# A change to a kernel

A Trainium2 kernel in raw Bass. Each change is traced through the code before it is run; then its result is given, and at the end why.

## The inputs

From the reference program:

~~~python
kernel_name = 'mk_decoder_preln_d2_seqx_r8_749c0c'
~~~

The reference program's inputs, by name, type and shape:

~~~text
x: float32 [4, 256, 256]
ctx_2048: float32 [4, 256, 256]
mask_BxS2_ik0: int32 [4, 256]
L0_attn_Wq: float32 [256, 32, 64]
L0_attn_bq: float32 [32, 64]
L0_attn_Wk: float32 [256, 8, 64]
L0_attn_bk: float32 [8, 64]
L0_attn_Wv: float32 [256, 8, 64]
L0_attn_bv: float32 [8, 64]
L0_attn_Wo: float32 [32, 64, 256]
L0_attn_bo: float32 [256]
L0_attn_sinks: float32 [32]
L0_xattn_Wq: float32 [256, 256]
L0_xattn_bq: float32 [256]
L0_xattn_Wk: float32 [256, 256]
L0_xattn_bk: float32 [256]
L0_xattn_Wv: float32 [256, 256]
L0_xattn_bv: float32 [256]
L0_xattn_Wo: float32 [256, 256]
L0_xattn_bo: float32 [256]
L0_xattn_ln_gamma: float32 [256]
L0_xattn_ln_beta: float32 [256]
L0_xattn_residual_scale: float32 []
L0_ffn_router_weight: float32 [8, 256]
L0_ffn_gate_up_proj: float32 [8, 352, 256]
L0_ffn_down_proj: float32 [8, 256, 176]
L0_ffn_sh_gate_w: float32 [704, 256]
L0_ffn_sh_up_w: float32 [704, 256]
L0_ffn_sh_down_w: float32 [256, 704]
L0_ffn_shared_gate_w: float32 [1, 256]
L1_attn_wq: float32 [2048, 256]
L1_attn_bq: float32 [2048]
L1_attn_wk: float32 [2048, 256]
L1_attn_bk: float32 [2048]
L1_attn_wv: float32 [2048, 256]
L1_attn_bv: float32 [2048]
L1_attn_wo: float32 [256, 2048]
L1_attn_bo: float32 [256]
L1_attn_ln_g: float32 [256]
L1_attn_ln_b: float32 [256]
L1_xattn_Wh: float32 [2, 128, 128]
L1_xattn_wg_w: float32 [256, 256]
L1_xattn_wo_w: float32 [256, 256]
L1_xattn_gn_gamma: float32 [256]
L1_xattn_gn_beta: float32 [256]
L1_ffn_W_q: float32 [256, 128]
L1_ffn_keys: float32 [2, 64, 64]
L1_ffn_down_embed: float32 [512, 256]
L1_ffn_up_embed: float32 [512, 256]
L1_ffn_gate_w: float32 [256, 1024]
L1_ffn_up_w: float32 [256, 1024]
L1_ffn_down_w: float32 [1024, 256]
~~~

## The kernel

This version passes the check below. Parts that the changes do not touch are left out, as marked.

~~~python
from contextlib import ExitStack
import numpy as np
import concourse.bass as bass
import concourse.mybir as mybir
from concourse.alu_op_type import AluOpType as ALU
F32 = mybir.dt.float32
F32R = mybir.dt.float32r
BF16 = mybir.dt.bfloat16
U32 = mybir.dt.uint32
ACT = mybir.ActivationFunctionType
AX = mybir.AxisListType
P = 128
B, S, D = 4, 256, 256
T = B * S
NT = T // P
KD = D // P
NC = 512
# ... lines 18 to 44 left out
class Kernel:
# ... lines 46 to 58 left out
    def place(self, ctx, *groups, side=None):
        for group in groups:
            self.arrived[group] = self.nc.alloc_semaphore(name=group + "_arrived")
# ... lines 62 to 69 left out
    def wait(self, eng, group):
        eng.wait_ge(self.arrived[group], 16 * len(AHEAD[group]))
    def sb(self, ctx, name, shape, dt=F32):
        return ctx.enter_context(self.nc.sbuf_tensor("sb_" + name, shape, dt))
    def ps(self, ctx, name, n=NC):
        return ctx.enter_context(self.nc.psum_tensor(name, [P, n], F32))
    def sem(self, name):
        s = self.nc.alloc_semaphore(name=name)
        self.sems.append(s)
        return s
# ... lines 80 to 83 left out
def spread(column, *dims):
# ... lines 85 to 90 left out
def low_of(nc, out, x, high):
    return nc.vector.tensor_tensor(out, x, high, ALU.subtract)
# ... lines 93 to 129 left out
def inverse_root(nc, pool, k, done, rstd_ready, turn, eps=LN_EPS, halves=range(2)):
# ... lines 131 to 136 left out
def turn_rows(nc, pe, k, banks, xn_ready, base, turned):
    per = NC // P
    for h in range(NH2):
        for t in range(per):
            pe.wait_ge(xn_ready, base + h * per + t + 1)
            for d in range(KD):
                last = nc.tensor.transpose(banks[d * NH2 + h][:, t * P:(t + 1) * P],
                                           k.xn[:, h * per + t, d * P:(d + 1) * P], k.tile["ident"][:, :])
        last.then_inc(turned, 1)
def attention_0(nc, k, src):
    with ExitStack() as ctx:
        sb = lambda name, shape, dt=F32: k.sb(ctx, "a0_" + name, shape, dt)
# ... lines 149 to 152 left out
        ws = [parts(f"w{i}", [P, A0_NQ]) for i in range(2)]
# ... lines 154 to 173 left out
        PT = [k.xn[:, 2 * h:2 * h + 2, :].rearrange("p c q -> p (c q)") for h in range(A0_R)]
# ... lines 175 to 178 left out
        sem = lambda name: k.sem("a0_" + name)
# ... lines 180 to 182 left out
        proj, roped, summed, k_summed = sem("proj"), sem("roped"), sem("summed"), sem("k_summed")
# ... lines 184 to 189 left out
        w_high, w_split, wo_high, wo_split = sem("w_high"), sem("w_split"), sem("wo_high"), sem("wo_split")
# ... lines 191 to 248 left out
        def _(pool):
# ... lines 250 to 254 left out
            def w_low(G, par):
                low(w_high, G + 1, w[par][:, 0:A0_NQ], [g[:, :] for g in ws[par]], w_split)
# ... lines 257 to 270 left out
            def normalise(G, par, b, h):
                pool.wait_ge(rec_ready, G * (2 * NB) + (2 * b + h // 2 + 1))
                part = Pm[b % 2][:, h, :, 0:S]
# ... lines 274 to 318 left out
        def _(act):
# ... lines 320 to 339 left out
            def exps(G, b, h):
# ... lines 341 to 347 left out
                for qt in range(2):
                    out = nc.scalar.activation(Pm[b % 2][:, h, qt, 0:S + 1], nS[:, h, qt, 0:S + 1], ACT.Exp,
                                               bias=nm[b % 2][:, h, qt:qt + 1], scale=-1.0,
# ... lines 351 to 392 left out
        def _(dve):
# ... lines 394 to 401 left out
            def rope(n, tt, bias, even, free, free_at):
# ... lines 403 to 406 left out
                row = lambda tab: tab[:, :].rearrange("p (o s) -> p o s", o=1).to_broadcast([P, 2, S])
# ... lines 408 to 644 left out
def norm_and_turn(nc, k, ctx, tag, banks, eps=LN_EPS, split=False, whole=True):
    sem = lambda name: k.sem(f"{tag}_{name}")
# ... lines 647 to 658 left out
    def part(tile, j):
# ... lines 660 to 683 left out
def cross_attention_0(nc, k, src):
    with ExitStack() as ctx:
        sb = lambda name, shape, dt=F32: k.sb(ctx, "x0_" + name, shape, dt)
# ... lines 687 to 698 left out
        PT = [sb(f"PT{i}", [P, 2, 2, S]) for i in range(X0_RING)]
# ... lines 700 to 708 left out
        sem = lambda name: k.sem("x0_" + name)
# ... lines 710 to 719 left out
        stated, rooted, mid, summed = sem("stated"), sem("rooted"), sem("mid"), sem("summed")
# ... lines 721 to 747 left out
        def _(act):
            k.wait(act, "x0")
            for m in range(KD):
                for half in range(NH2):
                    act.wait_ge(keyed, 2 * m + half + 1)
                    nc.scalar.activation(kT[:, m, half * NC:(half + 1) * NC], front[2 * m + half], ACT.Identity,
                                         bias=cols[:, 2 + m:3 + m]).then_inc(k_out, 1)
            on_scalar(act)
            def queries_out(b):
# ... lines 757 to 761 left out
                for e in range(2):
                    for m in range(KD):
                        out = nc.scalar.activation(qz[b % 2][:, e, m, :], half_of(pc, m), ACT.Identity,
                                                   bias=qbias[:, e, m:m + 1], scale=hmask[:, e:e + 1])
# ... lines 766 to 795 left out
        def _(dve):
# ... lines 797 to 815 left out
            def clip(n):
                b = quad(n // 2)[0]
                dve.wait_ge(probs, n + 1)
                for kt in range(2):
                    part = PT[n % X0_RING][:, :, kt, :]
# ... lines 821 to 877 left out
        def _(pe):
# ... lines 879 to 915 left out
            def scores(Q):
# ... lines 917 to 921 left out
                for kt in range(2):
                    for r in range(X0_ROWS):
                        strip = slice(r * X0_SLOT, (r + 1) * X0_SLOT)
                        at = (r % 2) * NC + kt * S
# ... lines 926 to 1001 left out
WT = 3 * D
def experts_0(nc, k, src):
    with ExitStack() as ctx:
        sb = lambda name, shape, dt=F32: k.sb(ctx, "m0_" + name, shape, dt)
        rw, iota = k.tile["m0_rw"], k.tile["m0_iota"]
        lg = sb("lg", [P, NT, M0_E + 1])
        top = sb("top", [P, NT, 8])
        at = sb("at", [P, NT, 8], U32)
        atf = sb("atf", [P, NT, 2])
# ... lines 1011 to 1031 left out
        sem = lambda name: k.sem("m0_" + name)
# ... lines 1033 to 1046 left out
        PAIRS = (M0_TILES - 3) // 2
# ... lines 1048 to 1127 left out
        def _(dve):
# ... lines 1129 to 1134 left out
            def h_low(n, par):
                for h in range(2):
                    dve.wait_ge(h_high, 2 * n + h + 1)
                    half = slice(h * NC, (h + 1) * NC)
                    low_of(nc, hs[par][1][:, half], hT[h][:, :], hs[par][0][:, half]).then_inc(h_split, 1)
# ... lines 1140 to 1142 left out
            k.wait(dve, "m0")
# ... lines 1144 to 1147 left out
            for t in range(NT):
                nc.vector.max(top[:, t, :], lg[:, t, 0:M0_E]).then_inc(routed, 1)
            for t in range(NT):
                dve.wait_ge(routed, t + 1)
                nc.vector.max_index(at[:, t, :], top[:, t, :], lg[:, t, 0:M0_E]).then_inc(lg_ready, 1)
            dve.wait_ge(lg_ready, 1 + NT)
            nc.vector.tensor_tensor(gap[:, :, 0:1], top[:, :, 1:2], top[:, :, 0:1], ALU.subtract)
            nc.vector.tensor_scalar(gap[:, :, 1:2], lg[:, :, M0_E:M0_E + 1], -1.0, None, ALU.mult).then_inc(gates, 1)
            nc.vector.tensor_copy(atf[:, :, :], at[:, :, 0:2]).then_inc(comb_ready, 1)
# ... lines 1157 to 1162 left out
            nc.vector.tensor_scalar(eg[:, :, :], eg[:, :, :], 1.0, None, ALU.add).then_inc(comb_ready, 1)
            dve.wait_ge(comb_ready, 4)
            nc.vector.reciprocal(share[:, :, 0:2], eg[:, :, :]).then_inc(comb_ready, 1)
            dve.wait_ge(comb_ready, 5)
            nc.vector.tensor_scalar(eg[:, :, 0:1], eg[:, :, 0:1], 1.0, None, ALU.subtract).then_inc(comb_ready, 1)
            dve.wait_ge(comb_ready, 6)
            nc.vector.tensor_tensor(share[:, :, 2:3], eg[:, :, 0:1], share[:, :, 0:1], ALU.mult).then_inc(comb_ready, 1)
# ... lines 1170 to 1177 left out
            nc.vector.tensor_tensor(comb[:, :, 0:M0_E], hot[:, :, 0, :], hot[:, :, 1, :], ALU.add).then_inc(comb_ready, 1)
            def times_up(n, par):
                for h in range(2):
# ... lines 1181 to 1183 left out
                    nc.vector.tensor_tensor(hu[h][:, :], sg[h][:, :], pu[h][:, :], ALU.mult).then_inc(up_done, 1)
            def times_combine(n, par):
                dve.wait_ge(cw_in[par], arrivals(n, par, 0))
                for h in range(2):
# ... lines 1188 to 1190 left out
                    nc.vector.tensor_tensor(hT[h][:, :], hu[h][:, :], cw[par][:, h * NC:(h + 1) * NC],
                                            ALU.mult).then_inc(h_ready, 1)
# ... lines 1193 to 1201 left out
            for a in range(4):
                nc.vector.tensor_tensor(k.x[:, 2 * a:2 * a + 2, :], acc[a][:, :].rearrange("p (t n) -> p t n", t=2),
                                        k.x[:, 2 * a:2 * a + 2, :], ALU.add).then_inc(added, 1)
            dve.wait_ge(added, 4)
        @block.tensor
        def _(pe):
            k.wait(pe, "m0")
# ... lines 1209 to 1227 left out
            def down(n, par, last=False):
                pe.wait_ge(dn_split, n + 1)
                for h in range(2):
                    pe.wait_ge(h_split, 2 * n + h + 1)
                    for t in range(h * NT // 2, (h + 1) * NT // 2):
                        out = split_product(nc, acc[t // 2][:, (t % 2) * D:(t % 2 + 1) * D],
                                            [g[:, t * P:(t + 1) * P] for g in hs[par]], [g[:, :] for g in dns[par]],
                                            start=False, stop=last, skip_group_check=True)
                out.then_inc(down_done, 1)
# ... lines 1237 to 1264 left out
def attention_1(nc, k, src):
    with ExitStack() as ctx:
        sb = lambda name, shape, dt=F32: k.sb(ctx, "a1_" + name, shape, dt)
# ... lines 1268 to 1272 left out
        ws = [parts(f"w{i}", [P, 2 * KD * P]) for i in range(2)]
# ... lines 1274 to 1287 left out
        PT = [sb(f"PT{i}", [P, 3, P]) for i in range(2)]
# ... lines 1289 to 1297 left out
        sem = lambda name: k.sem("a1_" + name)
        gate = sem("gate")
        w_in, wo_in, wv_in = [sem("w_in0"), sem("w_in1")], [sem("wo_in0"), sem("wo_in1")], sem("wv_in")
        w_high, w_split, wo_high, wo_split, wv_high, wv_split = (sem("w_high"), sem("w_split"), sem("wo_high"),
# ... lines 1302 to 1318 left out
        def after(H, b, lag):
# ... lines 1320 to 1324 left out
        def exists(H, b, lag, first, drain):
            return not ((first and b < lag) or (drain and b >= lag))
# ... lines 1327 to 1330 left out
        def w_arrived(eng, H, par):
            if isinstance(H, int):
                assert H >= 2
                eng.wait_ge(w_in[par], 16 * (H // 2))
            else:
                eng.wait_ge(w_in[par], H * 8 - 8 * par)
        def wo_arrived(eng, H, par):
            if not isinstance(H, int):
                eng.wait_ge(wo_in[par], H * 8 + 8 * par)
            elif H >= 1:
                eng.wait_ge(wo_in[par], 16 * (H // 2) + 16 * par)
        CHUNKS = {1: {0: (0, 1), 1: (2, 3), 2: (4,), 3: (5,)},
                  0: {0: (0, 1), 1: (2, 3), 2: (6,), 3: (7,)}}
        def chunks(par, b, last, drain):
            return () if last or drain else CHUNKS[par][b]
# ... lines 1346 to 1363 left out
        def _(pool):
# ... lines 1365 to 1367 left out
            def low(counter, n, whole, part, done, by=1):
                pool.wait_ge(counter, n)
                nc.gpsimd.tensor_tensor(part[1][:, :], whole, part[0][:, :], ALU.subtract).then_inc(done, by)
            def w_low(X, par):
                low(w_high, X + 1, w[par][:, 0:2 * KD * P], ws[par], w_split)
            def wo_low(X, par):
                low(wo_high, X + 1, wo[par][:, 0:D], wos[par], wo_split)
            def project(X, par, cc=range(4)):
                for c in cc:
                    pool.wait_ge(roped, X * 4 + (c + 1))
                    dst, half = (qT, kT)[c // 2][par], c % 2
                    nc.gpsimd.tensor_tensor(dst[:, half * NC:(half + 1) * NC],
                                            t1[c % 2][:, :, :].rearrange("p b s -> p (b s)"),
                                            t2[c % 2][:, :, :].rearrange("p b s -> p (b s)"),
                                            ALU.add).then_inc(chunk, 1)
            def step(H, par, first=False, last=False, drain=False):
                if drain or last:
# ... lines 1385 to 1389 left out
                if more(H, 2):
                    w_low(H + 2, par)
                wo_low(H + 1, 1 - par)
            w_low(0, 0)
            low(wv_high, 2, wv[:, :], wvs, wv_split, 2)
            w_low(1, 1)
# ... lines 1396 to 1399 left out
        def _(act):
            def w_to_high(X, par):
                if isinstance(X, int) and X < 2:
                    k.wait(act, "a1")
                else:
                    w_arrived(act, X, par)
                    act.wait_ge(proj, (X - 2) * 6 + 4)
                high_of(nc, ws[par][0][:, :], w[par][:, 0:2 * KD * P]).then_inc(w_high, 1)
# ... lines 1408 to 1419 left out
            def swap(X, par, c):
                n, kind = c % 2, c // 2
                act.wait_ge(proj, filled(X, c))
                if not before(X, c, 2):
                    act.wait_ge(chunk, X * 4 + (c - 1))
                bias = w[par][:, A1_W - 2 + kind:A1_W - 1 + kind]
                lo, hi = slice(0, 64), slice(64, 128)
                for a, b in ((lo, hi), (hi, lo)):
                    out = nc.scalar.activation(t2[n][a, :, :].rearrange("p b s -> p (b s)"), pp[n][b, :], ACT.Identity,
                                               bias=bias[b])
                out.then_inc(swapped, 1)
            def step(H, par, first=False, last=False, drain=False):
                for b in range(A1_U if not drain else 1):
                    cc = chunks(par, b, last, drain)
                    if exists(H, b, 1, first, drain):
                        h, u, _ = after(H, b, 1)
# ... lines 1436 to 1438 left out
                    if not drain:
# ... lines 1440 to 1442 left out
                        nc.scalar.activation(Pm[b % 2][:, 0:P], nS[b % 2][:, 0:P], ACT.Exp,
                                             bias=nm[b % 2][:, 0:1], scale=-1.0, accum_out=den[b][:, 0:1])
                        nc.scalar.activation(Pm[b % 2][:, P:3 * P], nS[b % 2][:, P:3 * P], ACT.Exp,
                                             bias=nm[b % 2][:, 1:2], scale=-1.0, accum_out=den[b][:, 1:2])\
                            .then_inc(probs, 1)
                    if not drain and not last:
# ... lines 1449 to 1458 left out
                    if exists(H, b, 1, first, drain):
                        h, u, _ = after(H, b, 1)
# ... lines 1461 to 1468 left out
        def _(dve):
            for half in range(2):
                row_stats(nc, dve, k, k.x, ln, 0, half)
            k.wait(dve, "a1")
# ... lines 1473 to 1479 left out
            for i, j in enumerate((0, 2, 1, 3)):
                dve.wait_ge(x_high, i + 1)
                low_of(nc, part_of(k.xs[1], j), turn_banks[j][:, :], part_of(k.xs[0], j)).then_inc(xT_ready, 1)
            def base_tile(t):
                nc.vector.tensor_tensor(k.x[:, t, :], k.x[:, t, :], rows[:, 2, :], ALU.add).then_inc(based, 1)
                dve.wait_ge(based, NT + 2 * t + 1)
                nc.vector.tensor_tensor(k.x[:, t, :], k.x[:, t, :], hn[:, t, :], ALU.add).then_inc(based, 1)
            def rope(X, par, c):
                n, kind = c % 2, c // 2
                bias = w[par][:, A1_W - 2 + kind:A1_W - 1 + kind]
                dve.wait_ge(swapped, X * 4 + (c + 1))
                table = lambda i: cs[:, 2 * kind + i:2 * kind + i + 1, :].to_broadcast([P, 2, S])
                nc.vector.scalar_tensor_tensor(out=t1[n][:, :, :], in0=pp[n][:, :].rearrange("p (b s) -> p b s", b=2),
                                               scalar=bias, in1=table(0), op0=ALU.add, op1=ALU.mult)
                nc.vector.tensor_tensor(t2[n][:, :, :], t2[n][:, :, :], table(1), ALU.mult).then_inc(roped, 1)
            def maxima(H, b):
# ... lines 1496 to 1498 left out
                dve.sem_inc(gate, 1)
                nc.vector.tensor_tensor_reduce(nS[b % 2][:, 0:P], pS[b % 2][:, 0:P], cmask[:, 0:P], -1.0, 3.0e38,
                                               ALU.add, ALU.min, nm[b % 2][:, 0:1])
                nc.vector.tensor_tensor_reduce(nS[b % 2][:, P:3 * P], pS[b % 2][:, P:3 * P], cmask[:, P:3 * P], -1.0,
                                               3.0e38, ALU.add, ALU.min, nm[b % 2][:, 1:2]).then_inc(maxed, 1)
            def values(X, c):
                dve.wait_ge(proj, filled(X, c))
                n = c - 4
                if not (isinstance(X, int) and X < 2):
                    dve.wait_ge(weighed, (X * A1_U + (n - 3)) if c < 6 else (X * A1_U + (n - 7)))
                first = (X if c < 6 else X - 1) * P
                bias = bv[:, first:first + 2 * P] if isinstance(X, int) else bv[:, bass.ds(first, 2 * P)]
                nc.vector.tensor_tensor(v[:, :, 2 * n:2 * n + 2, :],
                                        pp[c % 2][:, :].rearrange("p (t h n) -> p h t n", t=2, h=2),
                                        bias.rearrange("p (h o n) -> p h o n", h=2, o=1).to_broadcast([P, 2, 2, P]),
                                        ALU.add).then_inc(v_ready, 1)
            def invert(H, u):
# ... lines 1516 to 1518 left out
                nc.vector.reciprocal(rec[u][:, :], den[u][:, :]).then_inc(rec_ready, 1)
            def add_y(H, u):
# ... lines 1521 to 1524 left out
                for c in range(2):
                    out = nc.vector.scalar_tensor_tensor(out=k.x[:, 2 * u + c, :], in0=pY[:, c * D:(c + 1) * D],
                                                         scalar=rec[u][:, c:c + 1], in1=k.x[:, 2 * u + c, :],
                                                         op0=ALU.mult, op1=ALU.add)
                out.then_inc(added, 1)
            def low_OT(H, u):
                dve.wait_ge(OT_high, H * A1_U + (u + 1))
                low_of(nc, OT[u % 2][1][:, :], pO[u % 2][:, 0:2 * P], OT[u % 2][0][:, :]).then_inc(OT_ready, 1)
            def step(H, par, first=False, last=False, drain=False):
                ready = []
                for b in range(A1_U if not drain else 2):
                    cc = chunks(par, b, last, drain)
                    if not drain:
                        maxima(H, b)
                    if exists(H, b, 2, first, drain):
                        h, u, _ = after(H, b, 2)
# ... lines 1541 to 1548 left out
                    if exists(H, b, 1, first, drain):
                        h, u, _ = after(H, b, 1)
                        invert(h, u)
                    if exists(H, b, 2, first, drain):
                        h, u, _ = after(H, b, 2)
# ... lines 1554 to 1565 left out
        def _(pe):
            k.wait(pe, "a1")
            turn_rows(nc, pe, k, turn_banks, xn_ready, 0, turned)
            def chunk_of(X, par, c):
                if c < 2:
                    if not before(X, c, 2):
                        pe.wait_ge(v_ready, X * 2 + (c - 1))
                else:
                    pe.wait_ge(roped, X * 4 + (c - 1 if c < 6 else c - 3))
                if c == 0:
                    pe.wait_ge(w_split, X + 1)
                if c == 4:
                    pe.wait_ge(wv_split, X + 2)
                if c < 4:
                    for d in range(KD):
                        off = ((c // 2) * KD + d) * P
                        out = split_product(nc, pp[c % 2][:, :], [g[:, off:off + P] for g in ws[par]],
# ... lines 1583 to 1629 left out
            def step(H, par, first=False, last=False, drain=False):
                for b in range(A1_U if not drain else 2):
                    cc = chunks(par, b, last, drain)
                    if not drain:
                        scores(H, par, b)
                    if exists(H, b, 1, first, drain):
                        h, u, _ = after(H, b, 1)
# ... lines 1637 to 1639 left out
                    if exists(H, b, 2, first, drain):
                        h, u, x = after(H, b, 2)
                        project_out(h, par ^ x, u)
                    if exists(H, b, 1, first, drain):
                        h, u, x = after(H, b, 1)
# ... lines 1645 to 1654 left out
def retention_1(nc, k, src):
    with ExitStack() as ctx:
        sb = lambda name, shape, dt=F32: k.sb(ctx, "x1_" + name, shape, dt)
# ... lines 1658 to 1670 left out
        sem = lambda name: k.sem("x1_" + name)
        on_vector, on_gpsimd, on_tensor, on_scalar, (ln, rstd_ready, _, _) = \
# ... lines 1673 to 1686 left out
        def _(act):
# ... lines 1688 to 1703 left out
            for g in range(4):
                move(12 + g, W[:, 2 * g:2 * g + 2, :], ACT.Relu)
# ... lines 1706 to 1714 left out
        def _(dve):
            on_vector(dve)
            k.wait(dve, "x1")
            for h in range(X1_H):
                dve.wait_ge(scored, h + 1)
                nc.vector.tensor_tensor(raw[:, h, :], bb[h][:, 0:3 * P], decay[:, h, :], ALU.mult).then_inc(raw_ready, 1)
                dve.wait_ge(raw_ready, 2 * h + 1)
                nc.vector.scalar_tensor_tensor(out=A[:, h, 0:3 * P], in0=raw[:, h, :], scalar=-1.0, in1=raw[:, h, :],
                                               op0=ALU.mult, op1=ALU.max).then_inc(raw_ready, 1)
# ... lines 1724 to 1726 left out
            for t in range(NT):
                nc.vector.tensor_tensor(Wg[:, t, :], W[:, t, :], rows[:, 0, :], ALU.mult).then_inc(shaped, 1)
                nc.vector.tensor_tensor(Wb[:, t, :], W[:, t, :], rows[:, 1, :], ALU.mult).then_inc(shaped, 1)
# ... lines 1730 to 1736 left out
            for g in range(4):
                dve.wait_ge(projected, g + 1)
                nc.vector.tensor_tensor(k.x[:, 2 * g:2 * g + 2, :], ba[g][:, :].rearrange("p (t n) -> p t n", t=2),
                                        k.x[:, 2 * g:2 * g + 2, :], ALU.add).then_inc(added, 1)
            dve.wait_ge(added, 4)
        @block.tensor
        def _(pe):
            k.wait(pe, "x1")
            k.wait(pe, "ctx")
# ... lines 1746 to 1808 left out
F1_GT, F1_ET = 1024 // P, 512 // P
F1_KEYS, F1_TOP, F1_E, F1_R = 64, 8, 512, 64
def memory_1(nc, k, src):
    with ExitStack() as ctx:
        sb = lambda name, shape, dt=F32: k.sb(ctx, "f1_" + name, shape, dt)
        wq, keys, iota = k.tile["f1_wq"], k.tile["f1_keys"], k.tile["f1_iota"]
        QI = sb("QI", [F1_R, T, 2])
        R = sb("R", [P, 2, NT, F1_KEYS])
        top = sb("top", [P, 2, NT, F1_TOP])
        at = sb("at", [P, 2, NT, F1_TOP], U32)
        atf = sb("atf", [P, 2, NT, F1_TOP])
# ... lines 1820 to 1839 stand in the diff
        parts = lambda name, shape: [sb(f"{name}_{part}", shape, F32R) for part in ("high", "low")]
        ws = [parts(f"w{i}", [P, WT]) for i in range(2)]
        wqs = parts("wq", [P, KD * P])
        hT = [sb(f"hT{h}", [P, NC]) for h in range(2)]
        hs = [parts(f"h{i}", [P, T]) for i in range(2)]
        pg = [k.ps(ctx, f"f1_pg{i}") for i in range(2)]
        pu = [k.ps(ctx, f"f1_pu{i}") for i in range(2)]
        acc = [k.ps(ctx, f"f1_acc{i}") for i in range(4)]
        sem = lambda name: k.sem("f1_" + name)
        on_vector, on_gpsimd, on_tensor, on_scalar, lows_on_vector, x_split = \
            norm_and_turn(nc, k, ctx, "f1", [pg[0], pg[1], pu[0], pu[1]], split=True, whole=False)
# ... lines 1851 to 1868 stand in the diff
        block = ctx.enter_context(nc.Block())
        @block.sync
        def _(sp):
            for n in range(3, TILES):
                sp.wait_ge(dn_split, n - 2)
                sp.dma_start(w[n % 3][:, :], src["f1_w"][n]).then_inc(w_in[n % 3], 16)
        @block.gpsimd
        def _(pool):
# ... lines 1877 to 1909 stand in the diff
                if n >= 3:
                    act.wait_ge(w_in[n % 3], 16 * (n // 3))
                if n >= 2:
                    act.wait_ge(gated, 2 * n - 2)
                high_of(nc, ws[n % 2][0][:, columns(n)], w[n % 3][:, columns(n)]).then_inc(w_high, 1)
            def down_to_high(n):
# ... lines 1916 to 1932 stand in the diff
            on_scalar(act)
            for s in range(2):
# ... lines 1935 to 1945 stand in the diff
                    i = 2 * n + h
                    act.wait_ge(gated, i + 1)
                    if i >= 2:
                        act.wait_ge(h_ready, i - 1)
                    nc.scalar.activation(sg[h][:, :], pg[h][:, :], ACT.Silu).then_inc(silu_done, 1)
                down_to_high(n)
# ... lines 1952 to 1964 stand in the diff
            k.wait(dve, "f1")
            done = [0]
            def link(ins, wait=True):
                done[0] += 1
                ins.then_inc(step_done, 1)
# ... lines 1970 to 1981 stand in the diff
                    dve.wait_ge(silu_done, i + 1)
                    if n >= 1:
                        dve.wait_ge(h_split, i - 1)
                    nc.vector.tensor_tensor(hT[h][:, :], sg[h][:, :], pu[h][:, :], ALU.mult).then_inc(h_ready, 1)
                dve.wait_ge(dn_high, n + 1)
                low_of(nc, ws[n % 2][1][:, DOWN], w[n % 3][:, DOWN], ws[n % 2][0][:, DOWN]).then_inc(dn_split, 1)
                between(1)
                for h in range(2):
                    dve.wait_ge(h_high, 2 * n + h + 1)
                    half = slice(h * NC, (h + 1) * NC)
                    low_of(nc, hs[n % 2][1][:, half], hT[h][:, :], hs[n % 2][0][:, half]).then_inc(h_split, 1)
                between(2)
            def top_keys(j):
                for a in range(2):
                    out = nc.vector.max(top[:, a, j, :], R[:, a, j, :])
                link(out)
                for a in range(2):
# ... lines 1999 to 2075 stand in the diff
            out.then_inc(R_ready, 1)
            dve.wait_ge(R_ready, 1)
            for j in range(NT):
# ... lines 2079 to 2096 stand in the diff
                                        k.x[:, 2 * a:2 * a + 2, :], ALU.add).then_inc(added, 1)
            dve.wait_ge(added, 4)
        @block.tensor
        def _(pe):
            k.wait(pe, "f1")
            on_tensor(pe)
            pe.wait_ge(wq_split, 1)
            for s in range(2):
                for half in range(NH2):
                    pe.wait_ge(x_split, 2 * half + 2)
# ... lines 2107 to 2112 left out
            def gate_up(n):
                pe.wait_ge(w_split, n + 1)
                for h in range(2):
                    if n >= 1:
                        pe.wait_ge(h_ready, 2 * n + h - 1)
                    for bank, off in ((pg[h], 0), (pu[h], D)):
                        if off and n >= F1_GT:
                            continue
                        for d in range(KD):
                            out = split_product(nc, bank[:, :], [g[:, off + d * P:off + (d + 1) * P] for g in ws[n % 2]],
                                                [x[:, d, h * NC:(h + 1) * NC] for x in k.xs],
# ... lines 2124 to 2132 stand in the diff
                                                      PW[:, 4 * h + t, e * P:(e + 1) * P], k.tile["ident"][:, :])
                    out.then_inc(gated, 1)
            def down(n):
                for h in range(2):
                    if h == 0:
                        pe.wait_ge(dn_split, n + 1)
                    pe.wait_ge(h_split, 2 * n + h + 1)
                    for t in range(h * NT // 2, (h + 1) * NT // 2):
                        out = split_product(nc, acc[t // 2][:, (t % 2) * D:(t % 2 + 1) * D],
                                            [g[:, t * P:(t + 1) * P] for g in hs[n % 2]],
                                            [g[:, 2 * D:3 * D] for g in ws[n % 2]],
                                            start=False, stop=(n == TILES - 1), skip_group_check=True)
                out.then_inc(down_done, 1)
            pe.wait_ge(QI_ready, 4)
            for a in range(2):
                for j in range(NT):
                    rows_n = QI[:, a * NC + j * (P // 2):a * NC + (j + 1) * (P // 2), :].rearrange("r t s -> r (t s)")
                    out = nc.tensor.matmul(acc[a][:, j * F1_KEYS:(j + 1) * F1_KEYS], rows_n, keys[:, a, :],
# ... lines 2151 to 2157 left out
            for n in range(1, TILES):
                gate_up(n)
                down(n - 1)
            down(TILES - 1)
def program(nc, src, out):
    with ExitStack() as ctx:
# ... lines 2164 to 2166 left out
        k.place(first_layer, "a0", "x0", "m0", side="right")
        attention_0(nc, k, src)
        k.place(ctx, "a1", "x1", "f1")
# ... lines 2170 to 2177 left out
def layouts(a):
# ... lines 2179 to 2184 left out
    scale = A0_D ** -0.25
    c, s = (np.cos(ang) * scale).T, (np.sin(ang) * scale).T
# ... lines 2187 to 2189 left out
    far = np.abs(i[:, None] - i[None, :]) > A0_WIN
    out["a0_mask"] = np.where(far, MASKED, 0.0).astype(f).reshape(2, P, S).transpose(1, 0, 2).copy()
# ... lines 2192 to 2221 left out
    down = np.concatenate([a["L0_ffn_down_proj"].transpose(0, 2, 1).reshape(-1, D), a["L0_ffn_sh_down_w"].T])
# ... lines 2223 to 2225 left out
    out["m0_dn"] = np.concatenate([down, fill]).reshape(M0_TILES, P, D)
# ... lines 2227 to 2233 left out
    for scale in (P ** -0.5, 1.0):
        tabs += [np.concatenate([c, c]) * scale, np.concatenate([-s, s]) * scale]
# ... lines 2236 to 2252 left out
    ex = np.arange(S)[None, :] - np.arange(S)[:, None]
    dec = np.where(ex[None] <= 0, gam[:, None, None] ** ex[None], 0.0)
# ... lines 2255 to 2259 left out
    out["f1_iota"] = np.broadcast_to(np.arange(F1_E, dtype=f), (P, F1_E))
# ... lines 2261 to 2277 left out
~~~

## The check

Each version is built for the chip and then run in the instruction-level simulator with its race detector on. The run must end, and the outputs must be finite and agree with the reference within bounds. A version can fail by a data race, a semaphore race, a deadlock, NaN or inf, wrong values, a read of memory that it has not written, or a refusal by the build. The simulator fills memory that was never written with NaN and refuses most reads of bytes that still belong to an earlier tile.

## Change 1, to the kernel above

~~~diff
--- before.py
+++ after.py
@@ -1820,20 +1820,21 @@
         rank = sb("rank", [P, NT, F1_TOP, F1_TOP])
         best = sb("best", [P, NT, F1_TOP])
         place = sb("place", [P, NT, F1_TOP], U32)
-        row_col = sb("row_col", [P, 2, NT, F1_TOP], U32)
-        row_colf = sb("row_colf", [P, 2, NT, F1_TOP])
-        sel = sb("sel", [P, 2, NT, F1_TOP, F1_TOP])
-        key = sb("key", [P, 2, NT, F1_TOP])
-        expert = sb("expert", [P, NT, F1_TOP])
-        nexpert = sb("nexpert", [P, NT, F1_TOP])
-        ex = sb("ex", [P, NT, F1_TOP])
-        nex = sb("nex", [P, NT, F1_TOP])
-        tot = sb("tot", [P, NT, 2])
+        row = sb("row", [P, NT, F1_TOP], U32)
+        rowf = sb("rowf", [P, NT, F1_TOP])
+        pairs = sb("pairs", [P, NT, F1_TOP, F1_TOP])
+        in_row = sb("in_row", [P, NT, F1_TOP])
+        in_key = sb("in_key", [P, NT, F1_TOP])
+        below = sb("below", [P, NT, F1_TOP])
+        e_top = sb("e_top", [P, 2, NT, F1_TOP])
+        e_first = sb("e_first", [P, NT, F1_TOP])
+        e_second = sb("e_second", [P, NT, F1_KEYS])
+        row_w = sb("row_w", [P, NT, F1_TOP])
+        beyond = sb("beyond", [P, NT, F1_TOP])
+        tot = sb("tot", [P, NT, 3])
+        rank_of = sb("rank_of", [P, NT, F1_KEYS])
+        hit = sb("hit", [P, NT, F1_KEYS])
         PW = sb("PW", [P, NT, F1_E])
-        hotv = [sb(f"hotv{i}", [P, F1_E]) for i in range(3)]
-        hotp = [sb(f"hotp{i}", [P, F1_E]) for i in range(2)]
-        far = sb("far", [P, F1_E])
-        hota = [sb(f"hota{i}", [P, F1_E]) for i in range(3)]
         zeros = sb("zeros", [P, NC], BF16)
         w = [k.tile[f"f1_w{i}"] for i in range(3)]
         sg = [sb(f"sg{i}", [P, NC]) for i in range(2)]
@@ -1851,18 +1852,29 @@
         zero_set = sem("zero_set")
         w_in = [sem(f"w_in{i}") for i in range(3)]
         queried, QI_ready, routed, R_ready = sem("queried"), sem("QI_ready"), sem("routed"), sem("R_ready")
-        step_done, best_ready, ex_ready, mix_ready = sem("step_done"), sem("best_ready"), sem("ex_ready"), sem("mix_ready")
-        built, pool_step, pool_built = sem("built"), sem("pool_step"), sem("pool_built")
+        step_done, spreads_ready, ex_ready = sem("step_done"), sem("spreads_ready"), sem("ex_ready")
+        kept = sem("kept")
+        built, pool_built = sem("built"), sem("pool_built")
         wq_high, wq_split, w_high, w_split, h_high, h_split = (sem("wq_high"), sem("wq_split"), sem("w_high"),
                                                                sem("w_split"), sem("h_high"), sem("h_split"))
         dn_high, dn_split = sem("dn_high"), sem("dn_split")
-        far_ready, hot_ready, hot_used = sem("far_ready"), sem("hot_ready"), sem("hot_used")
         gated, silu_done, h_ready, down_done, added = (sem("gated"), sem("silu_done"), sem("h_ready"),
                                                        sem("down_done"), sem("added"))
         TILES = F1_GT + F1_ET
-        EXP_AT, ACT_SHARE = 1, 3
-        CUTS, SHARES = (0, 2, 4, 6), 6
-        DVE_TILES, POOL_TILES, ACT_TILES = (0, 1, 2, 3, 4), (7,), (5, 6)
+        EXP_AT = 1
+        PAIRS = NT // 2
+        POOL_PAIRS = (2, 3)
+        by_first = lambda x: x.rearrange("p t (a o) -> p t a o", o=1).to_broadcast([P, NT, F1_TOP, F1_TOP])
+        by_second = lambda x: x.rearrange("p t (o b) -> p t o b", o=1).to_broadcast([P, NT, F1_TOP, F1_TOP])
+        def grid(eng, part, pair):
+            n = 2
+            own = slice(2 * pair, 2 * pair + 2)
+            out = PW[:, own, :].rearrange("p t (a b) -> p t a b", a=F1_TOP)
+            along = lambda x: x[:, own, :].rearrange("p t (o b) -> p t o b", o=1).to_broadcast([P, n, F1_TOP, F1_KEYS])
+            down = lambda x: x[:, own, :].rearrange("p t (a o) -> p t a o", o=1).to_broadcast([P, n, F1_TOP, F1_KEYS])
+            if part == 0:
+                return eng.tensor_tensor(out, along(rank_of), down(below), ALU.is_gt)
+            return eng.tensor_tensor(out, out, along(e_second) if part == 1 else down(e_first), ALU.mult)
         def columns(n):
             return slice(0, 2 * D) if n < F1_GT else slice(0, D)
         DOWN = slice(2 * D, 3 * D)
@@ -1877,33 +1889,16 @@
             nc.gpsimd.memset(zeros[:, :], 0.0).then_inc(zero_set, 1)
             on_gpsimd(pool)
             k.wait(pool, "f1")
-            pool.wait_ge(mix_ready, 1)
-            def sum_of_scalars(i):
-                j, c = ACT_TILES[i // F1_TOP], i % F1_TOP
-                pool.wait_ge(hot_ready, i + 1)
-                if c == 0:
-                    nc.gpsimd.tensor_copy(PW[:, j, :], hota[i % 3][:, :]).then_inc(hot_used, 1)
-                else:
-                    pool.wait_ge(hot_used, i)
-                    nc.gpsimd.tensor_tensor(PW[:, j, :], PW[:, j, :], hota[i % 3][:, :], ALU.add).then_inc(hot_used, 1)
-            n = 0
-            of_scalar = 0
-            for j in POOL_TILES:
-                for c in range(F1_TOP):
-                    out = PW[:, j, :] if c == 0 else hotp[c % 2][:, :]
-                    nc.gpsimd.tensor_scalar(out, iota[:, :], expert[:, j, c:c + 1], ex[:, j, c:c + 1],
-                                            ALU.is_equal, ALU.mult).then_inc(pool_step, 1)
-                    n += 1
-                    if c:
-                        pool.wait_ge(pool_step, n)
-                        nc.gpsimd.tensor_tensor(PW[:, j, :], PW[:, j, :], hotp[c % 2][:, :], ALU.add)\
-                            .then_inc(pool_step, 1)
-                        n += 1
-                        pool.wait_ge(pool_step, n)
-                    for _ in range(len(ACT_TILES)):
-                        sum_of_scalars(of_scalar)
-                        of_scalar += 1
-            pool.sem_inc(pool_built, 1)
+            for n in range(TILES):
+                pool.wait_ge(w_high, n + 1)
+                nc.gpsimd.tensor_tensor(ws[n % 2][1][:, columns(n)], w[n % 3][:, columns(n)], ws[n % 2][0][:, columns(n)],
+                                        ALU.subtract).then_inc(w_split, 1)
+                if n in (6, 7):
+                    pair = POOL_PAIRS[n - 6]
+                    pool.wait_ge(kept, n - 5)
+                    for part in (1, 2):
+                        grid(nc.gpsimd, part, pair).then_inc(pool_built, 1)
+                        pool.wait_ge(pool_built, 2 * (n - 6) + part)
         @block.scalar
         def _(act):
             def w_to_high(n):
@@ -1916,17 +1911,6 @@
                 if n >= 2:
                     act.wait_ge(down_done, n - 1)
                 high_of(nc, ws[n % 2][0][:, DOWN], w[n % 3][:, DOWN]).then_inc(dn_high, 1)
-            def spread_on_scalar(i):
-                j, c = ACT_TILES[i // F1_TOP], i % F1_TOP
-                if i:
-                    act.wait_ge(hot_ready, i)
-                nc.scalar.activation(far[:, :], iota[:, :], ACT.Abs, bias=nexpert[:, j, c:c + 1])\
-                    .then_inc(far_ready, 1)
-                act.wait_ge(far_ready, i + 1)
-                if i >= 3:
-                    act.wait_ge(hot_used, i - 2)
-                nc.scalar.activation(hota[i % 3][:, :], far[:, :], ACT.Relu, bias=ex[:, j, c:c + 1],
-                                     scale=nex[:, j, c:c + 1]).then_inc(hot_ready, 1)
             k.wait(act, "f1")
             high_of(nc, wqs[0][:, :], wq[:, :, :].rearrange("p d n -> p (d n)")).then_inc(wq_high, 1)
             w_to_high(0)
@@ -1935,11 +1919,12 @@
                 for half in range(NH2):
                     act.wait_ge(queried, 2 * s + half + 1)
                     nc.scalar.copy(QI[:, half * NC:(half + 1) * NC, s], acc[2 * s + half][0:F1_R, :]).then_inc(QI_ready, 1)
-            spread = 0
             for n in range(TILES):
                 if n == EXP_AT:
-                    act.wait_ge(best_ready, 1)
-                    nc.scalar.activation(ex[:, :, :], ex[:, :, :], ACT.Exp).then_inc(ex_ready, 1)
+                    act.wait_ge(spreads_ready, 1)
+                    nc.scalar.activation(e_top[:, :, :, :], e_top[:, :, :, :], ACT.Exp)
+                    nc.scalar.activation(e_first[:, :, :], e_first[:, :, :], ACT.Exp)
+                    nc.scalar.activation(e_second[:, :, :], e_second[:, :, :], ACT.Exp).then_inc(ex_ready, 1)
                 if n + 1 < TILES:
                     w_to_high(n + 1)
                 for h in range(2):
@@ -1952,13 +1937,6 @@
                 for h in range(2):
                     act.wait_ge(h_ready, 2 * n + h + 1)
                     high_of(nc, hs[n % 2][0][:, h * NC:(h + 1) * NC], hT[h][:, :]).then_inc(h_high, 1)
-                if n > EXP_AT and n < F1_GT:
-                    if spread == 0:
-                        act.wait_ge(mix_ready, 1)
-                    for _ in range(ACT_SHARE):
-                        if spread < len(ACT_TILES) * F1_TOP:
-                            spread_on_scalar(spread)
-                            spread += 1
         @block.vector
         def _(dve):
             on_vector(dve)
@@ -1970,12 +1948,7 @@
                 if wait:
                     dve.wait_ge(step_done, done[0])
                 return done[0]
-            def w_low(n):
-                dve.wait_ge(w_high, n + 1)
-                low_of(nc, ws[n % 2][1][:, columns(n)], w[n % 3][:, columns(n)], ws[n % 2][0][:, columns(n)]).then_inc(w_split, 1)
             def tile_of(n, between=lambda part: None):
-                if n + 1 < TILES:
-                    w_low(n + 1)
                 between(0)
                 for h in range(2):
                     i = 2 * n + h
@@ -1999,77 +1972,96 @@
                     out = nc.vector.max_index(at[:, a, j, :], top[:, a, j, :], R[:, a, j, :])
                 out.then_inc(step_done, 1)
                 done[0] += 1
-            by_first = lambda x: x[:, :, :].rearrange("p t (a o) -> p t a o", o=1).to_broadcast([P, NT, F1_TOP, F1_TOP])
-            by_second = lambda x: x[:, :, :].rearrange("p t (o b) -> p t o b", o=1).to_broadcast([P, NT, F1_TOP, F1_TOP])
+            step8 = lambda how, **one: iota[:, 0:F1_TOP].rearrange(how, **one).to_broadcast([P, NT, F1_TOP, F1_TOP])
+            first8 = step8("p (o n q) -> p o n q", o=1, q=1)
+            second8 = step8("p (o q n) -> p o q n", o=1, q=1)
+            def spreads():
+                dve.wait_ge(step_done, done[0])
+                link(nc.vector.tensor_copy(atf[:, :, :, :], at[:, :, :, :]), wait=False)
+                for a in range(2):
+                    nc.vector.tensor_tensor(e_top[:, a, :, :], top[:, a, :, :],
+                                            top[:, a, :, 0:1].to_broadcast([P, NT, F1_TOP]), ALU.subtract)
+                nc.vector.tensor_tensor(e_first[:, :, :], R[:, 0, :, 0:F1_TOP],
+                                        top[:, 0, :, 0:1].to_broadcast([P, NT, F1_TOP]), ALU.subtract)
+                nc.vector.tensor_tensor(e_second[:, :, :], R[:, 1, :, :],
+                                        top[:, 1, :, 0:1].to_broadcast([P, NT, F1_KEYS]), ALU.subtract).then_inc(spreads_ready, 1)
             def best_sums():
-                dve.wait_ge(step_done, done[0])
-                nc.vector.tensor_copy(atf[:, :, :, :], at[:, :, :, :])
                 link(nc.vector.tensor_tensor(rank[:, :, :, :], by_first(top[:, 0, :, :]), by_second(top[:, 1, :, :]), ALU.add))
                 flat = lambda j: rank[:, j, :, :].rearrange("p a b -> p (a b)")
                 for j in range(NT):
                     out = nc.vector.max(best[:, j, :], flat(j))
                 link(out)
-                nc.vector.tensor_tensor(ex[:, :, :], best[:, :, :], best[:, :, 0:1].to_broadcast([P, NT, F1_TOP]),
-                                        ALU.subtract).then_inc(best_ready, 1)
                 for j in range(NT):
                     out = nc.vector.max_index(place[:, j, :], best[:, j, :], flat(j))
                 link(out)
-            def experts_of():
-                nc.vector.tensor_scalar(row_col[:, 0, :, :], place[:, :, :], 3, None, ALU.logical_shift_right)
-                link(nc.vector.tensor_scalar(row_col[:, 1, :, :], place[:, :, :], 7, None, ALU.bitwise_and))
-                link(nc.vector.tensor_copy(row_colf[:, :, :, :], row_col[:, :, :, :]))
-                step8 = iota[:, 0:F1_TOP].rearrange("p (o q n) -> p o q n", o=1, q=1).to_broadcast([P, NT, F1_TOP, F1_TOP])
-                for a in range(2):
-                    out = nc.vector.tensor_tensor(sel[:, a, :, :, :], by_first(row_colf[:, a, :, :]), step8, ALU.is_equal)
-                link(out)
-                for a in range(2):
-                    out = nc.vector.tensor_tensor(sel[:, a, :, :, :], sel[:, a, :, :, :], by_second(atf[:, a, :, :]), ALU.mult)
-                link(out)
-                for a in range(2):
-                    out = nc.vector.tensor_reduce(key[:, a, :, :], sel[:, a, :, :, :], AX.X, ALU.add)
-                link(out)
-                link(nc.vector.scalar_tensor_tensor(out=expert[:, :, :], in0=key[:, 0, :, :], scalar=float(F1_KEYS),
-                                                    in1=key[:, 1, :, :], op0=ALU.mult, op1=ALU.add))
-                link(nc.vector.tensor_scalar(expert[:, :, :], expert[:, :, :], float(F1_E - 1), None, ALU.min))
-                link(nc.vector.tensor_scalar(nexpert[:, :, :], expert[:, :, :], -1.0, None, ALU.mult))
-            def mix():
+            def counts():
+                link(nc.vector.tensor_scalar(row[:, :, :], place[:, :, :], 3, None, ALU.logical_shift_right))
+                link(nc.vector.tensor_copy(rowf[:, :, :], row[:, :, :]))
+                link(nc.vector.tensor_tensor(pairs[:, :, :, :], by_second(rowf[:, :, :]), first8, ALU.is_equal))
+                link(nc.vector.tensor_reduce(in_row[:, :, :], pairs[:, :, :, :], AX.X, ALU.add))
+            def limits():
+                link(nc.vector.tensor_tensor(pairs[:, :, :, :], by_second(atf[:, 0, :, :]), first8, ALU.is_equal))
+                link(nc.vector.tensor_tensor(pairs[:, :, :, :], pairs[:, :, :, :], by_second(in_row[:, :, :]), ALU.mult))
+                link(nc.vector.tensor_reduce(in_key[:, :, :], pairs[:, :, :, :], AX.X, ALU.add))
+                link(nc.vector.tensor_scalar(below[:, :, :], in_key[:, :, :], -1.0, float(F1_TOP), ALU.mult, ALU.add))
+            def totals():
                 dve.wait_ge(ex_ready, 1)
-                link(nc.vector.tensor_reduce(tot[:, :, 0], ex[:, :, :], AX.X, ALU.add))
-                link(nc.vector.reciprocal(tot[:, :, 1], tot[:, :, 0]))
-                link(nc.vector.tensor_tensor(ex[:, :, :], ex[:, :, :], tot[:, :, 1:2].to_broadcast([P, NT, F1_TOP]),
-                                             ALU.mult))
-                nc.vector.tensor_scalar(nex[:, :, :], ex[:, :, :], -1.0, None, ALU.mult).then_inc(mix_ready, 1)
-                dve.wait_ge(mix_ready, 1)
-            summed = [0, 0]
-            def spread_weight(i):
-                j, c = DVE_TILES[i // F1_TOP], i % F1_TOP
-                if summed[0]:
-                    dve.wait_ge(step_done, summed[0])
-                link(nc.vector.tensor_scalar(hotv[i % 3][:, :], iota[:, :], expert[:, j, c:c + 1], ex[:, j, c:c + 1],
-                                             ALU.is_equal, ALU.mult), wait=False)
-            def add_weight(i, after):
-                j, c = DVE_TILES[i // F1_TOP], i % F1_TOP
-                dve.wait_ge(step_done, after)
-                if c:
-                    out = nc.vector.tensor_tensor(PW[:, j, :], PW[:, j, :], hotv[i % 3][:, :], ALU.add)
-                else:
-                    out = nc.vector.tensor_copy(PW[:, j, :], hotv[i % 3][:, :])
-                summed[:] = [summed[1], link(out, wait=False)]
-                if c == F1_TOP - 1:
-                    dve.wait_ge(step_done, done[0])
-                    dve.sem_inc(built, 1)
-            def spread_weights(first, last):
+                link(nc.vector.tensor_tensor(pairs[:, :, :, :], second8, by_first(in_row[:, :, :]), ALU.is_lt))
+                link(nc.vector.tensor_tensor(pairs[:, :, :, :], pairs[:, :, :, :], by_second(e_top[:, 1, :, :]), ALU.mult))
+                link(nc.vector.tensor_reduce(row_w[:, :, :], pairs[:, :, :, :], AX.X, ALU.add))
+                nc.vector.tensor_scalar(beyond[:, :, :], atf[:, 0, :, :], float(F1_E // F1_KEYS), None, ALU.is_ge)
+                link(nc.vector.tensor_tensor(row_w[:, :, :], row_w[:, :, :], e_top[:, 0, :, :], ALU.mult))
+                nc.vector.tensor_reduce(tot[:, :, 0], row_w[:, :, :], AX.X, ALU.add)
+                link(nc.vector.tensor_tensor(beyond[:, :, :], beyond[:, :, :], row_w[:, :, :], ALU.mult))
+                nc.vector.reciprocal(tot[:, :, 1], tot[:, :, 0])
+                link(nc.vector.tensor_reduce(tot[:, :, 2], beyond[:, :, :], AX.X, ALU.add))
+                nc.vector.tensor_tensor(tot[:, :, 2], tot[:, :, 2], tot[:, :, 1], ALU.mult)
+                link(nc.vector.tensor_tensor(e_first[:, :, :], e_first[:, :, :],
+                                             tot[:, :, 1:2].to_broadcast([P, NT, F1_TOP]), ALU.mult))
+            def ranks(first, last):
+                keys_row = iota[:, 0:F1_KEYS].rearrange("p (o n) -> p o n", o=1).to_broadcast([P, NT, F1_KEYS])
                 dve.wait_ge(step_done, done[0])
-                for i in range(first, last):
-                    spread_weight(i)
-                    if i > first:
-                        add_weight(i - 1, done[0] - 1)
-                if last > first:
-                    add_weight(last - 1, done[0])
+                for c in range(first, last):
+                    link(nc.vector.tensor_tensor(hit[:, :, :], keys_row, atf[:, 1, :, c:c + 1].to_broadcast([P, NT, F1_KEYS]),
+                                                 ALU.is_equal))
+                    if c == 0:
+                        link(nc.vector.tensor_scalar(rank_of[:, :, :], hit[:, :, :], float(F1_TOP), None, ALU.mult))
+                    else:
+                        link(nc.vector.scalar_tensor_tensor(out=rank_of[:, :, :], in0=hit[:, :, :], scalar=float(F1_TOP - c),
+                                                            in1=rank_of[:, :, :], op0=ALU.mult, op1=ALU.add))
+            def kept_for_pool():
+                for pair in POOL_PAIRS:
+                    grid(nc.vector, 0, pair).then_inc(kept, 1)
+            def expert_weights(pair):
+                for part in range(3):
+                    link(grid(nc.vector, part, pair))
+            def last_expert():
+                dve.wait_ge(step_done, done[0])
+                dve.wait_ge(pool_built, 2 * len(POOL_PAIRS))
+                last = PW[:, :, F1_E - 1:F1_E]
+                nc.vector.tensor_tensor(last, last, tot[:, :, 2:3], ALU.add).then_inc(built, 1)
+            def build(n, part):
+                if n == 1 and part == 1:
+                    best_sums()
+                if n == 2 and part == 0:
+                    counts()
+                if n == 2 and part == 1:
+                    limits()
+                if n == 3 and part < 2:
+                    ranks(2 * part, 2 * part + 2)
+                if n == 4 and part < 2:
+                    ranks(4 + 2 * part, 6 + 2 * part)
+                if n == 5 and part == 0:
+                    totals()
+                if n == 5 and part == 1:
+                    kept_for_pool()
+                if n in (6, 7) and part == 1:
+                    expert_weights(n - 6)
+                if n == 7 and part == 2:
+                    last_expert()
             dve.wait_ge(wq_high, 1)
             low_of(nc, wqs[1][:, :], wq[:, :, :].rearrange("p d n -> p (d n)"), wqs[0][:, :]).then_inc(wq_split, 1)
             lows_on_vector(dve)
-            w_low(0)
             dve.wait_ge(routed, 1)
             for a in range(2):
                 out = nc.vector.tensor_copy(R[:, a, :, :], acc[a][:, :].rearrange("p (t n) -> p t n", t=NT))
@@ -2079,18 +2071,9 @@
                 top_keys(j)
                 if j == NT // 2 - 1:
                     tile_of(0)
-            best_sums()
-            tile_of(1)
-            experts_of()
-            mix()
-            WEIGHTS = len(DVE_TILES) * F1_TOP
-            at_part = lambda i: min(WEIGHTS, i * WEIGHTS // (SHARES * (F1_GT - 2)))
-            for n in range(2, TILES):
-                base = (n - 2) * SHARES
-                if n < F1_GT:
-                    tile_of(n, lambda part: spread_weights(at_part(base + CUTS[part]), at_part(base + CUTS[part + 1])))
-                else:
-                    tile_of(n)
+            spreads()
+            for n in range(1, TILES):
+                tile_of(n, lambda part: build(n, part))
             dve.wait_ge(down_done, TILES)
             for a in range(4):
                 nc.vector.tensor_tensor(k.x[:, 2 * a:2 * a + 2, :], acc[a][:, :].rearrange("p (t n) -> p t n", t=2),
@@ -2124,9 +2107,7 @@
                                                 start=(d == 0), stop=(d == KD - 1))
                     if n >= F1_GT:
                         if n == F1_GT and h == 0:
-                            pe.wait_ge(built, len(DVE_TILES))
-                            pe.wait_ge(hot_used, len(ACT_TILES) * F1_TOP)
-                            pe.wait_ge(pool_built, 1)
+                            pe.wait_ge(built, 1)
                         e = n - F1_GT
                         for t in range(4):
                             out = nc.tensor.transpose(pu[h][:, t * P:(t + 1) * P],
~~~

### Trace

1. Hunks, in order.
- Tiles: `row_col`, `sel`, `key`, `expert`, `ex`, `hotv`, `hotp`, `far`, `hota` and others go; `row`, `rowf`, `pairs`, `in_row`, `in_key`, `below`, `e_top`, `e_first`, `e_second`, `row_w`, `beyond`, `rank_of`, `hit` come; `tot` grows to 3.
- Semaphores: `spreads_ready` and `kept` come; `best_ready`, `mix_ready`, `pool_step`, `far_ready`, `hot_ready`, `hot_used` go. `grid` is new.
- GpSimd: takes the `w_split` subtractions for all tiles, plus two thirds of the grid for pairs 2 and 3.
- ScalarE: the spreading goes; three Exp replace one.
- VectorE: `w_low` goes; the routing is re-derived and dealt out through `build(n, part)`.
- TensorE: at tile 8 it waits only `built >= 1`.

2. Space. `sel` (4096 B), three `hotv`, two `hotp`, `far` and three `hota` (nine times 2048 B) leave. `pairs`, `e_second`, `rank_of` and `hit` add 2048 B each, the rest a few hundred bytes. The total shrinks.

3. Shapes of `grid`. PW[:, own, :] is [P, 2, 512], viewed as [P, 2, 8, 64]. `along` gives [P,2,1,64] broadcast over 8, and `down` gives [P,2,8,1] broadcast over 64. All three agree with three free dims. Operands are SBUF fp32, so GpSimd may run its share, which is only `mult`. `first8` is [P,1,8,1] and `second8` [P,1,1,8], both broadcast to [P,8,8,8]. Legal.

4. Does the arithmetic equal the old result?
- `counts`: pairs[a,b] = (rowf[b] == a), summed over b, gives in_row[a], the number of winners in row a. Since both top lists are sorted, the winners of a row are a prefix of the second list.
- `limits`: pairs[a,b] = (atf0[b] == a) * in_row[b], so in_key[a] is the count for first key a in 0..7, and below = 8 - in_key.
- `ranks`: a second key of rank c gets 8 - c, any other gets 0. First trip c=0 writes hit*8; c=3 adds 5; c=7 adds 1.
- rank_of > below means 8-c > 8-in_key, thus c < in_key. A zero never passes because below >= 0.
- Weights: e_first*e_second = exp(R0-m0+R1-m1), which is exp(sum - best sum), over tot0. The old index was key0*64+key1, matching a*64+b.
- The old code clamped to 511. First keys >= 8 are exactly the experts >= 512; `beyond` sums their weights into tot2, and `last_expert` adds that to column 511.
The values agree, with every exponent at most 0.

5. Reads after writes on VectorE. The Trainium skill says a same-engine read after write needs a semaphore.
- `spreads`: waits `step_done` for the last `max_index`; the four subtractions read `top` and `R`, finished earlier. The `atf` copy is not waited there, but `best_sums` begins with a `link` that waits a later count.
- `totals`: `beyond` has no increment, but the next `link` waits a later instruction on a strict FIFO engine. The tot0 reduce precedes the linked `beyond` product, after which `reciprocal` reads tot0. tot2's multiply follows the linked reduce, which also follows `reciprocal`. The final `e_first` scaling reads tot1 likewise.
- `pairs` is rewritten only after each reduction was linked; `hit` too.
No stale read remains.

6. Exp handshake. ScalarE at n=1 waits `spreads_ready >= 1`, carried by the last of the subtractions. VectorE reaches it after `tile_of(0)`, whose needs (`silu_done` 1, 2, `dn_high` 1, `h_high` 1, 2) all come from ScalarE's n=0. `ex_ready` is on the third Exp and waited in `totals` at n=5. No cycle.

7. Moving `w_low` to GpSimd: is the write to ws[n%2][1] safe against the matmuls of tile n-2? GpSimd waits `w_high >= n+1`; ScalarE raised it after `act.wait_ge(gated, 2 * n - 2)`, so gate_up(n-2) is finished. For n=2 this is 2, for n=8 it is 14, for n=11 it is 20. DOWN columns are disjoint. The F32R output on GpSimd also appears in `low` of attention_1 as a legal form.

8. Can the weight DMA overwrite w[n%3] while GpSimd still reads it? SP waits `dn_split >= n-2`, tile n-3's. That VectorE subtraction follows waits on `silu_done`, ScalarE waited `gated`, and TensorE waited `w_split >= (n-3)+1`, which is GpSimd's finished read. For n=3, `dn_split` 1 follows `silu_done` 2, `gated` 2, `w_split` 1. Ordered. The arrival side runs through `w_in` and `w_high`.

9. Removed ordering at the start: `w_low(0)` stood after `lows_on_vector(dve)`, so `w_split` 1 used to imply that VectorE had finished the turn banks pg/pu. Can gate_up(0) now overwrite them early? TensorE still runs `pe.wait_ge(x_split, 2 * half + 2)`, reaching 4 before the queries and before gate_up(0). The body that increments `x_split` is left out, but the four parts (KD by NH2) fit a final count of 4, and the query products need all the low halves. This closes on the printed wait.

10. GpSimd grid and progress. At n=6 it finishes w_low(6), then waits `kept >= 1`; at n=7 `kept >= 2`. VectorE gives both at tile 5 part 1, after `totals`. Tile 5 needs `w_split` 6, already posted by n=5. Part 1 ends with `pool_built` 1, waited as 2*0+1; part 2 with 2; n=7 gives 3 and 4, each waited. Thus the in-place second multiply follows the first. e_second's Exp reaches GpSimd through `ex_ready`, VectorE and `kept`.

11. VectorE builds pairs 0 and 1 at tiles 6 and 7. `last_expert` at tile 7 part 2 waits `pool_built >= 4` and its own `step_done`, then raises `built`. GpSimd's n=7 needs only `w_high` 8, raised by ScalarE in its n=6, and the already posted `kept`.

12. TensorE order is gate_up(8), then down(7). gate_up(8) now stalls until `built`, after tile 7's h_split. Does tile 7 on VectorE need down(7)? ScalarE's down_to_high(7) waits `down_done` 6, that is down(5); down(6) precedes gate_up(8). ScalarE's w_to_high(8) needs `gated` 14 and DMA 8, which needs `dn_split` 6. No cycle.

13. PW readers: the transposes at tiles 8 to 11 follow `built`, which follows VectorE's grids, GpSimd's 4 increments and column 511's add. Every element of all eight tiles is written by part 0 first: pairs 2, 3 in `kept_for_pool`, 0, 1 in `expert_weights`. Each semaphore has one incrementing engine.

14. Names: the visible remaining code uses none of the removed tiles or semaphores. The left-out lines of TensorE cannot be seen.

15. Weighing: no fault found. The riskiest new access is GpSimd's write of ws low halves and its read of w[n%3], closed by `gated` behind `w_high` and by `pe.wait_ge(w_split, n + 1)` before `dn_split`. The forecast is that the version passes, with a remaining chance in near ties of the scores or unseen lines.

Verdict before the run: it passes the check (chance of passing: 85 in 100).

### Result

The version passed the check. It also gave the right result on a Trainium2 chip.

## Why change 1 passed

A near version failed with a semaphore race:

~~~text
SemaphoreRace: PE (I-10433) waits for semaphore $188 f1_w_split >= 1, which can be met by DVE (I-10052) (incremented it to 1) and also by Pool (I-9784) (incremented it to 2): on hardware the wait may pass after either.
~~~

From that version to this one:

~~~diff
--- before.py
+++ after.py
@@ -1890,5 +1890,5 @@
             on_gpsimd(pool)
             k.wait(pool, "f1")
-            for n in range(1, TILES):
+            for n in range(TILES):
                 pool.wait_ge(w_high, n + 1)
                 nc.gpsimd.tensor_tensor(ws[n % 2][1][:, columns(n)], w[n % 3][:, columns(n)], ws[n % 2][0][:, columns(n)],
@@ -1949,7 +1949,4 @@
                     dve.wait_ge(step_done, done[0])
                 return done[0]
-            def w_low(n):
-                dve.wait_ge(w_high, n + 1)
-                low_of(nc, ws[n % 2][1][:, columns(n)], w[n % 3][:, columns(n)], ws[n % 2][0][:, columns(n)]).then_inc(w_split, 1)
             def tile_of(n, between=lambda part: None):
                 between(0)
@@ -2056,7 +2053,7 @@
                     ranks(4 + 2 * part, 6 + 2 * part)
                 if n == 5 and part == 0:
+                    totals()
+                if n == 5 and part == 1:
                     kept_for_pool()
-                if n == 5 and part == 1:
-                    totals()
                 if n in (6, 7) and part == 1:
                     expert_weights(n - 6)
@@ -2066,5 +2063,4 @@
             low_of(nc, wqs[1][:, :], wq[:, :, :].rearrange("p d n -> p (d n)"), wqs[0][:, :]).then_inc(wq_split, 1)
             lows_on_vector(dve)
-            w_low(0)
             dve.wait_ge(routed, 1)
             for a in range(2):
~~~

The place most easily broken is the move of the `columns(n)` low halves of `ws` from VectorE to GpSimd. It holds because `w_split` now has one incrementing engine for the whole block: `for n in range(TILES):` on GpSimd raises it for every tile, and `w_low`, with its call `w_low(0)`, is gone from VectorE. TensorE's `pe.wait_ge(w_split, n + 1)` therefore counts increments from a single in-order queue, each attached to the subtraction that it reports.

The near version kept `w_low(0)` on VectorE and started GpSimd at `range(1, TILES)`. Nothing held GpSimd's first increment behind VectorE's or behind PE's wait: both waited only `w_high`. The message says this: PE's wait for `f1_w_split >= 1` "can be met by DVE (I-10052)" and "also by Pool (I-9784)". Had tile 1's increment come first, gate_up(0) could have read a low half not yet written.

The near version also ran `kept_for_pool()` before `totals()`. Part 0 reads only `rank_of` and `below`, but `kept` lets GpSimd go on to `e_first`, which `totals` scales in place. In this version `totals()` comes first; its closing `link` waits for that scaling, so `kept` covers it. The message does not name that second hazard; it is likely, not run on its own.

The rule that a wait must not be open to either of two unordered increments comes from the message.

The trace in hindsight. The forecast was right. Step 13's "Each semaphore has one incrementing engine" is the deciding fact, though only asserted; step 7 covers the overwrite and step 10 the order of `totals` and `kept`. The result settles the doubt about near ties of scores for the check's inputs. Step 9 rests partly on left-out lines for the increments of `x_split`, and step 14 on unseen TensorE lines; the pass agrees with both. Recounting gives `gated` 2, 14 and 20 for n = 2, 8 and 11, and `pool_built` 1 to 4, as written. Step 9's "reaching 4 before the queries" is too strong: the wait stands inside the loop over `half`, so the first query follows only `x_split` 2, and 4 is reached from the second half on; its conclusion for gate_up(0) stands.

To carry over. When work that increments a semaphore moves to another engine, check that every increment moves with it, or that each increment that a wait does not count is ordered after that wait or after the increments that it counts; and check that a handoff semaphore is raised after every in-place write of what the receiver will read.
